# Routing phase rework: logits halves summed on the tensor engine, per-choice counting, five-part slot tables, and a reordered start of the first expert's operands

A Trainium2 kernel in raw Bass, reviewed for correctness before it was run.

## The reference

~~~python
import numpy as np
import jax
import jax.numpy as jnp
def _softmax(x, axis=-1):
    return jax.nn.softmax(x, axis=axis)
def _gelu(x):
    return jax.nn.gelu(x, approximate=True)
def _silu(x):
    return jax.nn.silu(x)
def _sigmoid(x):
    return jax.nn.sigmoid(x)
def _layernorm(x, axis=-1, eps=1e-05):
    m = jnp.mean(x, axis=axis, keepdims=True)
    v = jnp.var(x, axis=axis, keepdims=True)
    return (x - m) / jnp.sqrt(v + eps)
def _scatter_add(tgt, idx, src, axis=0):
    return tgt.at[idx].add(src)
def _segment_sum(src, seg, n):
    return jax.ops.segment_sum(src, seg, n)
kernel_name = 'mk_adaln_ffn_d1_seqx_r2_fff9f0'
def setup_inputs(seed: int=0):
    np.random.seed(seed)
    _w = jnp.asarray
    def _rec_inputs():
        import jax
        import jax.numpy as jnp
        _rk = jax.random.key(seed)
        x = -0.0003929 + 0.9999 * jax.random.normal(jax.random.fold_in(_rk, 1), (4, 1024, 512), jnp.float32)
        _lenS = 1024 - jax.random.randint(jax.random.fold_in(_rk, 7), (4,), 0, max(1, 1024 // 4) + 1, jnp.int32)
        _lenS2 = 1024 - jax.random.randint(jax.random.fold_in(_rk, 8), (4,), 0, max(1, 1024 // 4) + 1, jnp.int32)
        cond_256 = -0.0209273 + 1.04763 * jax.random.normal(jax.random.fold_in(_rk, 11), (4, 128), jnp.float32)
        return (x, cond_256)
    x, cond_256 = _rec_inputs()
    def _L0_cond_setup():
        import jax, jax.numpy as jnp
        import numpy as np
        EPS = 1e-08
        def hamilton(q1, q2):
            w1, x1, y1, z1 = (q1[..., i, :] for i in range(4))
            w2, x2, y2, z2 = (q2[..., i, :] for i in range(4))
            w = w1 * w2 - x1 * x2 - y1 * y2 - z1 * z2
            x = w1 * x2 + x1 * w2 + y1 * z2 - z1 * y2
            y = w1 * y2 - x1 * z2 + y1 * w2 + z1 * x2
            z = w1 * z2 + x1 * y2 - y1 * x2 + z1 * w2
            return jnp.stack([w, x, y, z], axis=-2)
        def _normalize(q):
            return q / jnp.sqrt(jnp.sum(q * q, axis=0, keepdims=True) + EPS)
        key = jax.random.key(seed)
        k1, k2, k3, k4 = jax.random.split(key, 4)
        B, T, d_model = (4, 2048, 512)
        quat_dim = d_model // 4
        x = jax.random.normal(k1, (B, T, d_model), dtype=jnp.float32)
        q_left = jax.random.normal(k2, (4, quat_dim), dtype=jnp.float32)
        q_right = jax.random.normal(k3, (4, quat_dim), dtype=jnp.float32)
        spectral_gate = jax.random.uniform(k4, (1, 1, 1, quat_dim), dtype=jnp.float32)
        return {'x': x, 'q_left': q_left, 'q_right': q_right, 'spectral_gate': spectral_gate}
    _L0_cond_all = _L0_cond_setup()
    _L0_cond_in = {k: v for k, v in _L0_cond_all.items() if k in ('q_right', 'spectral_gate')}
    del _L0_cond_all
    def _L0_ffn_setup():
        import jax, jax.numpy as jnp
        import numpy as np
        E = 8
        K = 2
        D = 512
        H = 2048
        CAP_FACTOR = 1.0
        key = jax.random.key(seed)
        ks = jax.random.split(key, 5)
        x = jax.random.normal(ks[0], (4, 1024, D), jnp.float32)
        gate_w = jax.random.normal(ks[1], (E, D), jnp.float32) * 0.02
        fc1_w = jax.random.normal(ks[2], (E, H, D), jnp.float32) * 0.02
        fc1_b = jnp.zeros((E, 1, H), jnp.float32)
        fc2_w = jax.random.normal(ks[3], (E, H, D), jnp.float32) * 0.02
        fc2_b = jnp.zeros((E, 1, D), jnp.float32)
        return {'x': x, 'gate_w': gate_w, 'fc1_w': fc1_w, 'fc1_b': fc1_b, 'fc2_w': fc2_w, 'fc2_b': fc2_b}
    _L0_ffn_all = _L0_ffn_setup()
    _L0_ffn_in = {k: v for k, v in _L0_ffn_all.items() if k in ('gate_w', 'fc1_w', 'fc1_b', 'fc2_w', 'fc2_b')}
    del _L0_ffn_all
    return {'x': x, 'cond_256': cond_256, 'L0_cond_q_right': _L0_cond_in['q_right'], 'L0_cond_spectral_gate': _L0_cond_in['spectral_gate'], 'L0_ffn_gate_w': _L0_ffn_in['gate_w'], 'L0_ffn_fc1_w': _L0_ffn_in['fc1_w'], 'L0_ffn_fc1_b': _L0_ffn_in['fc1_b'], 'L0_ffn_fc2_w': _L0_ffn_in['fc2_w'], 'L0_ffn_fc2_b': _L0_ffn_in['fc2_b']}
def reference(x, cond_256, L0_cond_q_right, L0_cond_spectral_gate, L0_ffn_gate_w, L0_ffn_fc1_w, L0_ffn_fc1_b, L0_ffn_fc2_w, L0_ffn_fc2_b):
    import jax
    import jax.numpy as jnp
    def _L0_cond_ref(x, q_left, q_right, spectral_gate):
        import jax, jax.numpy as jnp
        import numpy as np
        EPS = 1e-08
        def hamilton(q1, q2):
            w1, x1, y1, z1 = (q1[..., i, :] for i in range(4))
            w2, x2, y2, z2 = (q2[..., i, :] for i in range(4))
            w = w1 * w2 - x1 * x2 - y1 * y2 - z1 * z2
            x = w1 * x2 + x1 * w2 + y1 * z2 - z1 * y2
            y = w1 * y2 - x1 * z2 + y1 * w2 + z1 * x2
            z = w1 * z2 + x1 * y2 - y1 * x2 + z1 * w2
            return jnp.stack([w, x, y, z], axis=-2)
        def _normalize(q):
            return q / jnp.sqrt(jnp.sum(q * q, axis=0, keepdims=True) + EPS)
        B, T, d_model = x.shape
        quat_dim = d_model // 4
        x_quat = x.reshape(B, T, 4, quat_dim)
        x_spectral = jnp.fft.fft(x_quat, axis=1)
        x_filtered = jnp.fft.ifft(x_spectral * spectral_gate, axis=1).real.astype(x.dtype)
        q_left_n = _normalize(q_left)
        q_right_n = _normalize(q_right)
        conj_sign = jnp.array([1.0, -1.0, -1.0, -1.0], dtype=x.dtype)[:, None]
        q_right_conj = q_right_n * conj_sign
        x_right = hamilton(x_filtered, q_right_conj)
        x_rotated = hamilton(q_left_n, x_right)
        return x_rotated.reshape(B, T, d_model)
    def _L0_ffn_ref(x, gate_w, fc1_w, fc1_b, fc2_w, fc2_b):
        import jax, jax.numpy as jnp
        import numpy as np
        E = 8
        K = 2
        D = 512
        H = 2048
        CAP_FACTOR = 1.0
        B, S, Dm = x.shape
        xf = x.reshape(-1, Dm)
        N = xf.shape[0]
        cap = int(K * CAP_FACTOR * ((N + E - 1) // E))
        logits = xf @ gate_w.T
        scores = jax.nn.softmax(logits, axis=-1)
        topv, topi = jax.lax.top_k(scores, K)
        gates = topv / jnp.sum(topv, axis=-1, keepdims=True)
        offset = jnp.zeros((E,), jnp.int32)
        locs = []
        for j in range(K):
            mask = jax.nn.one_hot(topi[:, j], E, dtype=jnp.int32)
            loc_in = jnp.cumsum(mask, axis=0) - 1 + offset[None, :]
            locs.append(jnp.take_along_axis(loc_in, topi[:, j:j + 1], axis=1)[:, 0])
            offset = offset + mask.sum(axis=0)
        loc = jnp.stack(locs, axis=1)
        valid = loc < cap
        flat_idx = jnp.where(valid, topi * cap + loc, 0)
        w = valid.astype(xf.dtype)
        disp = jnp.zeros((E * cap, Dm), xf.dtype)
        disp = disp.at[flat_idx.reshape(-1)].add((xf[:, None, :] * w[:, :, None]).reshape(-1, Dm))
        de = disp.reshape(E, cap, Dm)
        h = jax.nn.relu(jnp.einsum('ecd,ehd->ech', de, fc1_w) + fc1_b)
        eo = jnp.einsum('ech,ehd->ecd', h, fc2_w) + fc2_b
        gathered = eo.reshape(E * cap, Dm)[flat_idx]
        out = jnp.sum(gathered * (gates * w)[:, :, None], axis=1)
        return out.reshape(B, S, Dm)
    x = x + _L0_ffn_ref(_L0_cond_ref(x, cond_256, L0_cond_q_right, L0_cond_spectral_gate), L0_ffn_gate_w, L0_ffn_fc1_w, L0_ffn_fc1_b, L0_ffn_fc2_w, L0_ffn_fc2_b)
    return x
_drawn_inputs = setup_inputs
def setup_inputs(seed=0):
    import zlib
    import numpy as np
    out = dict(_drawn_inputs(seed))
    spreads = {'L0_ffn_fc1_b': (0.0, 0.1), 'L0_ffn_fc2_b': (0.0, 0.1)}
    factors = {}
    for name, (base, spread) in spreads.items():
        noise = np.random.default_rng([zlib.crc32(name.encode()), seed]).standard_normal(out[name].shape)
        drawn = base * np.exp(spread * noise) if base else spread * noise
        out[name] = jnp.asarray(drawn.astype(out[name].dtype))
    for name, factor in factors.items():
        out[name] = (out[name] * factor).astype(out[name].dtype)
    return out
~~~

## The kernel before

This version passed the check below.

Parts that the change does not touch are left out, as marked.

~~~python
from contextlib import ExitStack
import concourse.bass as bass
from concourse import mybir
F32 = mybir.dt.float32
F32R = mybir.dt.float32r
I32 = mybir.dt.int32
BF16 = mybir.dt.bfloat16
ACT = mybir.ActivationFunctionType
ALU = mybir.AluOpType
X = mybir.AxisListType.X
ds = bass.ds
P = 128
def program(nc, x, cond, q_right, spectral, gate_w, fc1_w, fc1_b, fc2_w, fc2_b, out):
    B, S, D = x.shape
    E, H, _ = fc1_w.shape
    TOKENS = B * S
    TOPK = 2
    CAP = TOPK * (TOKENS // E)
    Q = D // P
    TJ = TOKENS // P
    HT = H // P
    SLAB = 512
    SB = SLAB // P
    BLOCKS = E * CAP // P
    GROUPS = HT // 2
    STEPS = 2 * HT
    UNIT = SLAB // 2
    XC = 4
    CHUNKS = TJ // XC
    XBUF = 4
    LAG = 3
    UNITS = CHUNKS * Q
    JH = TJ // 2
    BLK = 32
    W1_DMAS = P // BLK
    SKIP = 2 * TOKENS
    APART = 16
    A22, A11, A12, S1, S2, S3, S4 = range(7)
    B11, B21, T2, T3, T1, T4, B22 = range(7)
    FIRST_ORDER = (B11, B21, T2, T1, T3, T4, B22)
    NEXT_ORDER = (B11, T1, T2, B21, T3, T4, B22)
    BANK_C11, BANK_P5 = 1, 2
    EO = (4, 0)
    ROWS1 = 12
    KEPT = 3
    PHASE2 = (13, 14, 15, 12) + tuple(range(12))
    VERSIONS = STEPS - KEPT
# ... lines 48 to 54 left out
    slots_dram = nc.dram_tensor("slots_dram", [2, 2, P, D], F32, kind="Internal").ap()
    gates_dram = nc.dram_tensor("gates_dram", [TOKENS * E, 1], F32, kind="Internal").ap()
    ctx = ExitStack()
    with ctx:
        def sb(name, shape, dt=F32, where=ctx):
            return where.enter_context(nc.sbuf_tensor(name, shape, dt))
        def sem(name):
            return ctx.enter_context(nc.semaphore(name))
# ... lines 63 to 92 left out
        qn = sb("qn", [P, 2, Q], where=early)
        sign = sb("sign", [P, 2, Q, Q], where=early)
        spread = sb("spread", [P, 2, Q, Q], where=early)
        factor = sb("factor", [P, 2, Q, Q], where=early)
        rot_terms = sb("rot_terms", [P, Q, Q, Q], where=early)
        gwT = sb("gwT", [P, Q, E], where=early)
        grot = sb("grot", [P, Q, E], where=early)
        grot_terms = sb("grot_terms", [P, Q, E, Q], where=early)
        grot_hl = sb("grot_hl", [P, Q, 2 * E], F32R, where=early)
        lg = sb("lg", [P, TJ, E], where=early)
        j1 = sb("j1", [P, TJ], BF16, where=early)
        part_i = sb("part_i", [P, 1], I32, where=early)
        part_f = sb("part_f", [P, 1], where=early)
        first_i = sb("first_i", [P, E], I32, where=early)
        first_f = sb("first_f", [P, E], where=early)
        spaced = sb("spaced", [P, BLOCKS, 2], BF16, where=early)
        ones = sb("ones", [P, P], where=early)
        before = sb("before", [P, P], where=early)
        carry = sb("carry", [P, TOPK * E, TJ], where=early)
        dl = sb("dl", [P, TJ, E], where=early)
        ex = sb("ex", [P, TJ, E], where=early)
# ... lines 114 to 150 left out
        diag = rows[:, 0:2, :].rearrange("p b (k n) -> p (b k) n", n=P)
        x_upper = x_turned[:, :, :, :].rearrange("p b q n -> p (b q n)").rearrange("p (u j n) -> p u j n", u=2, j=Q)
        slab_rows = (rows[:, :, :], h1[:, ROWS1:ROWS1 + SB, :])
        ps = ctx.enter_context(nc.psum_tensor("ps", [P, 8, SLAB], F32))
        eo = ps[:, 0:Q, :]
        hp = ps[:, 4:6, :]
        wp_all = ps[:, 6, :]
        xp_all = ps[:, 7, :]
        xth = ps[:, :, :].rearrange("p a (b n) -> p (a b) n", b=2)
        logits_hl = xp_all.rearrange("p (j a e) -> p j a e", a=2, e=E)
        ahead_ps = hp[:, 0, 0:TOPK * E]
        token_ps = hp[:, 0, 0:2 * BLOCKS].rearrange("p (a q) -> p a q", a=2)
        small_ps = wp_all[:, 0:9]
        gw_ps = wp_all[:, 16:16 + Q * E]
        b1_ps = wp_all[:, P:P + E * HT]
        small_in, gw_in, b1_in = sem("small_in"), sem("gw_in"), sem("b1_in")
        x_in0 = [sem(f"x_in0_{q}") for q in range(Q)]
        x_in = [x_in0] + [[sem(f"x_in{c}_{n}") for n in range(2 if c == 1 else 1)] for c in range(1, CHUNKS)]
        x0_in = [sem(f"x0_in{b}") for b in range(2 * SB)]
        out_init = sem("out_init")
        w1_in = [sem(f"w1_in{t}") for t in range(2)]
# ... lines 172 to 212 left out
        def last_step(v):
            e, n = v // VERSIONS, v % VERSIONS
            return e * STEPS + (n if n < HT - KEPT else n + KEPT)
        def load_cut(eng, to, rows_128, arrived):
            cut = rows_128.rearrange("(hq r) (k dq c) -> dq r k hq c", r=BLK, k=Q, c=BLK)
            for dq in range(W1_DMAS):
                part = to[dq * BLK:(dq + 1) * BLK, :].rearrange("r (k hq c) -> r k hq c", k=Q, c=BLK)
                eng.dma_start(part, cut[dq]).then_inc(arrived, 16)
        def await_step(eng, N):
            if N % HT == HT - 1:
# ... lines 223 to 227 left out
        def _(sp):
            sp.dma_start(small[0:Q, :], cond).then_inc(small_in, 16)
            sp.dma_start(small[Q:2 * Q, :], q_right).then_inc(small_in, 16)
            sp.dma_start(small[2 * Q:2 * Q + 1, :], spectral.rearrange("a b c d -> (a b c) d")).then_inc(small_in, 16)
            sp.dma_start(gw_nat[:, :], gate_w).then_inc(gw_in, 16)
            for q in range(Q):
                sp.dma_start(x_all[:, 0:XC, q * P:(q + 1) * P], x_tiles[:, 0:XC, q * P:(q + 1) * P]).then_inc(x_in0[q], 16)
            for n in range(2):
                half = slice(n * D // 2, (n + 1) * D // 2)
                sp.dma_start(x_all[:, XC:2 * XC, half], x_tiles[:, XC:2 * XC, half]).then_inc(x_in[1][n], 16)
            for c in range(2, CHUNKS):
                tiles = slice(XC * c, XC * (c + 1))
                sp.dma_start(x_all[:, tiles, :], x_tiles[:, tiles, :]).then_inc(x_in[c][0], 16)
            sp.dma_start(b1_nat[:, :], fc1_b.rearrange("e a (t p) -> (e a t) p", p=P)).then_inc(b1_in, 16)
            def load_w1(G):
                for t in range(2):
                    if G:
                        sp.wait_ge(w1_T, 2 * (G - 1) + t + 1)
                    row = (2 * G + t) * P
                    load_cut(sp, w1_raw[:, t, :], w1_rows[row:row + P, :], w1_in[t])
            def load_w2(v):
                if v >= 3:
                    sp.wait_ge(w2_ready, v - 2)
                e, n = v // VERSIONS, v % VERSIONS
                row = (e * HT + (n if n < HT else PHASE2[n - HT + KEPT])) * P
                sp.dma_start(w2_raw[:, v % 3, :], w2_rows[row:row + P, :]).then_inc(w2_in[v % 3], 16)
            def cut_x(V):
                sp.wait_ge(cut_out[V % 2], 16 * (V // 2 + 1))
                for bb in range(2):
                    load_cut(sp, x_blk[:, V % 2 * 2 + bb, :], slots_dram[V % 2, bb], cut_in[V % 2])
            load_w1(0)
            for v in range(3):
                load_w2(v)
            for c in range(CHUNKS):
                tiles = slice(XC * c, XC * (c + 1))
                for arrived in x_in[c]:
                    sp.wait_ge(arrived, 16)
                sp.dma_start(out_tiles[:, tiles, :], x_all[:, tiles, :]).then_inc(out_init, 16)
            load_w1(1)
            load_w1(2)
            cut_x(0)
            cut_x(1)
            for e in range(E):
                last = e == E - 1
                for g in range(GROUPS):
                    G, N = e * GROUPS + g, e * STEPS + 2 * g
                    if not last and g == (2 if e else 4):
                        cut_x(4 * e + 3)
                    if e < E - 2 and g == (5 if e else 6):
                        cut_x(4 * e + 4)
                    if e < E - 2 and g == (6 if e else 7):
# ... lines 279 to 285 left out
                for tile in range(HT):
                    N = e * STEPS + HT + tile
# ... lines 288 to 292 left out
        def _(pool):
            chain = [0]
            def link(ins):
                chain[0] += 1
                ins.then_inc(pool_chain, 1)
                pool.wait_ge(pool_chain, chain[0])
            link(pool.memset(ident[:, :], 0.0))
            pool.affine_select(out=ident[:, :], in_=ident[:, :], compare_op=ALU.not_equal, fill=1.0, base=0,
                               pattern=[[-1, P]], channel_multiplier=1).then_inc(consts_ready, 1)
            link(pool.memset(sign[:, :, :, :], 1.0))
            NEGATIVE = (((0, 1), (0, 2), (0, 3), (1, 2), (2, 3), (3, 1)), ((1, 0), (1, 2), (2, 0), (2, 3), (3, 0), (3, 1)))
            for a in range(2):
                for i, j in NEGATIVE[a]:
                    ins = pool.memset(sign[:, a, i, j:j + 1], -1.0)
            ins.then_inc(signs_ready, 1)
            pool.iota(part_i[:, :], pattern=[[0, 1]], base=0, channel_multiplier=1)
            pool.iota(j1[:, :], pattern=[[1, TJ]], base=1, channel_multiplier=0, allow_small_or_imprecise_dtypes=True)
            pool.iota(first_i[:, :], pattern=[[-1, E]], base=E, channel_multiplier=0)
            pool.iota(expert_i[:, :], pattern=[[1, E], [0, BLOCKS // E]], base=0, channel_multiplier=0).then_inc(consts_ready, 1)
            pool.iota(spaced[:, :, :], pattern=[[APART, E], [1, BLOCKS // E], [0, 2]], base=0, channel_multiplier=0,
                      allow_small_or_imprecise_dtypes=True)
            pool.iota(value[:, :, :], pattern=[[1, P], [0, 2]], base=1, channel_multiplier=0,
                      allow_small_or_imprecise_dtypes=True)
            link(pool.memset(ones[:, :], 1.0))
            link(pool.memset(carry[:, :, :], 1.0))
            pool.memset(carry[:, :, 0:1], 0.0)
            pool.affine_select(out=before[:, :], in_=ones[:, :], compare_op=ALU.is_gt, fill=0.0, base=0,
                               pattern=[[1, P]], channel_multiplier=-1).then_inc(consts_ready, 1)
            mx, v2 = st[:, 0, :], st[:, 3, :]
            pool.wait_ge(masked, 1)
            pool.tensor_tensor(dl[:, :, :], score[:, :, :], mx.unsqueeze(2).to_broadcast([P, TJ, E]), ALU.subtract
                               ).then_inc(shifted, 1)
            pool.wait_ge(exps_ready, 1)
            link(pool.tensor_tensor(ex_sums[:, :, 0:4], ex[:, :, 0:4], ex[:, :, 4:8], ALU.add))
            link(pool.tensor_tensor(ex_sums[:, :, 4:6], ex_sums[:, :, 0:2], ex_sums[:, :, 2:4], ALU.add))
            pool.wait_ge(counts_ready, 1)
            pool.tensor_tensor(gate_parts[:, 0, :], v2, mx, ALU.subtract).then_inc(shifted, 1)
            link(pool.tensor_tensor(gate_parts[:, 2, :], ex_sums[:, :, 4], ex_sums[:, :, 5], ALU.add))
            pool.tensor_scalar(gate_parts[:, 2, :], gate_parts[:, 2, :], 1.0, None, ALU.add).then_inc(sums_made, 1)
            pool.indirect_dma_start(
                rows[:, SB - 1, :], None, x_rows,
                bass.IndirectOffsetOnAxis(ap=part_i[:, 0:1], axis=0)).then_inc(idle_in, 16)
            pool.wait_ge(idle_in, 16)
            pool.wait_ge(slots_ready, 1)
            for b in range(2 * SB):
                pool.indirect_dma_start(
                    x0_rows[:, b, :], None, x_rows,
                    bass.IndirectOffsetOnAxis(ap=gather_row[:, b:b + 1], axis=0)).then_inc(x0_in[b], 16)
            pool.wait_ge(tables_ready, 1)
            def make_gates():
# ... lines 343 to 348 left out
                link(ins)
                pool.tensor_tensor(gm[:, :, :], gm[:, :, :], wt[:, :, :], ALU.add).then_inc(gates_ready, 1)
                pool.wait_ge(gates_ready, 1)
                pool.dma_start(gates_dram.rearrange("(p j e) a -> p j (e a)", j=TJ, e=E), gm[:, :, :]).then_inc(gates_stored, 16)
            def gather_x(V):
# ... lines 354 to 356 left out
                for bb in range(2):
                    at = (V + 4) * 2 + bb
                    pool.indirect_dma_start(
                        to[:, bb, :], None, x_rows,
                        bass.IndirectOffsetOnAxis(ap=gather_row[:, at:at + 1], axis=0)).then_inc(blk_in[bb], 16)
            def store_x(V):
                to = x_blk[:, V % 2 * 2:V % 2 * 2 + 2, :]
# ... lines 364 to 369 left out
            def gather_gates(e):
                if e:
                    pool.wait_ge(gates_in, 16 * 2 * SB * e)
                for at in range(2 * SB * e, 2 * SB * (e + 1)):
                    pool.indirect_dma_start(
                        gates[:, at:at + 1], None, gates_dram,
                        bass.IndirectOffsetOnAxis(ap=gate_row[:, at:at + 1], axis=0)).then_inc(gates_in, 16)
            def gather_rows(s):
                for b in range(SB):
                    at = SB * s + b
                    pool.indirect_dma_start(
                        slab_rows[s % 2][:, b, :], None, out_rows,
                        bass.IndirectOffsetOnAxis(ap=gather_row[:, at:at + 1], axis=0)).then_inc(rows_in, 16)
            def scatter_rows(s):
                for b in range(SB):
                    at = SB * s + b
                    pool.wait_ge(sums_ready, at + 1)
                    pool.indirect_dma_start(
                        out_rows, bass.IndirectOffsetOnAxis(ap=scatter_row[:, at:at + 1], axis=0),
                        slab_rows[s % 2][:, b, :], None, bounds_check=TOKENS - 1, oob_is_err=False).then_inc(rows_out, 16)
                pool.wait_ge(rows_out, 16 * SB * (s + 1))
            def load_b2(e):
# ... lines 392 to 426 left out
        def _(act):
            act.wait_ge(squares_ready, 1)
            act.activation(nrm[:, 2:4], nrm[:, 0:2], ACT.Sqrt).then_inc(norms_ready, 1)
            def w1_high_parts(G, part):
                act.wait_ge(w1_T, 2 * (G + 1))
                if part == 0:
                    act.activation(w1c_hi[:, G, 0:3, :], w1t[:, 1:4, :], ACT.Copy).then_inc(w1a_hi_ready, 1)
                else:
                    act.wait_ge(w1_sums, 4 * (G + 1))
                    act.activation(w1c_hi[:, G, 3:7, :], w1t[:, 4:8, :], ACT.Copy).then_inc(w1_hi_ready, 1)
            def keep_logits(g):
                act.wait_ge(xT_used, Q * (g + 1))
                if g >= 2:
                    act.wait_ge(logits_T, g - 1)
                act.activation(logitsT[:, g % 2, :], hp[0:2 * E, g % 2, :], ACT.Copy).then_inc(logitsT_kept, 1)
            for u in range(UNITS):
                act.wait_ge(xT_ps, u + 1)
                if u >= XBUF:
                    act.wait_ge(xT_used, u - XBUF + 1)
                act.activation(xT_hi[:, u % XBUF, :], eo[:, u % Q, :], ACT.Copy).then_inc(xT_hi_ready, 1)
                if u % Q == Q - 1 and u >= Q:
                    keep_logits(u // Q - 1)
            keep_logits(CHUNKS - 1)
            w1_high_parts(0, 0)
            w1_high_parts(0, 1)
            act.wait_ge(consts_ready, 1)
            act.wait_ge(grot_ready, 1)
            for k in range(2 * Q):
                ins = act.activation(diag[:, k, :], ident[:, :], ACT.Copy, scale=rot[:, k // Q, k % Q:k % Q + 1])
            ins.then_inc(diag_ready, 1)
            act.wait_ge(shifted, 1)
            act.activation(ex[:, :, :], dl[:, :, :], ACT.Exp).then_inc(exps_ready, 1)
            act.wait_ge(b1_T, 1)
            act.activation(b1T[:, :], b1_ps, ACT.Copy).then_inc(b1_kept, 1)
            act.wait_ge(consts_ready, 2)
            act.wait_ge(part_ready, 1)
            for c in range(2 * TOPK):
                k, pairs = c // 2, slice(c % 2 * JH // 2, (c % 2 + 1) * JH // 2)
                act.wait_ge(hot_t_ready, c + 1)
                act.activation(hot_q[:, k, pairs, 1, :, :], hot_t[:, c % 2, :, :, :], ACT.Copy, scale=part_f[:, :]
                               ).then_inc(hots_p_ready, 1)
            act.wait_ge(shifted, 2)
            act.activation(gate_parts[:, 1, :], gate_parts[:, 0, :], ACT.Exp).then_inc(exps_ready, 1)
            def w1_high(G):
                act.wait_ge(w1_sums, 4 * (G + 1))
                if G >= 2:
                    act.wait_ge(p3_done, G - 1)
                act.activation(w1c_hi[:, G % 2, :, :], w1t[:, 1:8, :], ACT.Copy).then_inc(w1_hi_ready, 1)
            def w2_high(N):
                v = version(N)
                act.wait_ge(w2_in[v % 3], 16 * (v // 3 + 1))
                if v >= 3:
                    await_step(act, last_step(v - 3))
                act.activation(w2_hi[:, v % 3, :], w2_raw[:, v % 3, :], ACT.Copy).then_inc(w2_hi_ready, 1)
            def y_high(e, slot, made, src):
                act.wait_ge(rotated, rotated_by(e, 1, 3 if e else 6))
                if made:
                    act.wait_ge(yt_done, 4 * e + made)
                if e:
                    act.wait_ge(p3_done, GROUPS * e)
                act.activation(yc_hi[:, slot, :, :], src, ACT.Copy).then_inc(yc_hi_ready, 1)
            y11, y12 = yfull[:, 0:2, 0:SLAB], yfull[:, 0:2, SLAB:2 * SLAB]
            y21, y22 = yfull[:, 2:4, 0:SLAB], yfull[:, 2:4, SLAB:2 * SLAB]
            def first_term(src, to, parts=range(Q)):
                for i in parts:
                    act.activation(to(i), src, ACT.Copy, scale=rot[:, i, 0:1]).then_inc(y0_done, 1)
            def first_of_slab(e, t, parts):
                act.wait_ge(cut_T, 8 * (e - 1) + 4 * (t + 1))
# ... lines 495 to 516 left out
            def seed_eo(s, b):
                act.wait_ge(b2_in, 16 * (s // 2 + 1))
                act.activation(ps[:, EO[s % 2] + b, :], b2_bc[:, :], ACT.Copy).then_inc(eo_seeded, 1)
            act.wait_ge(slots_ready, 1)
            act.wait_ge(out_init, 16 * CHUNKS)
            w1_high_parts(1, 0)
            for u in range(4):
# ... lines 524 to 526 left out
                else:
                    act.activation(x_upper[:, u - 2, :, :].rearrange("p j n -> p (j n)"),
                                   ps[:, 2 * u:2 * u + 2, :].rearrange("p b n -> p (b n)"), ACT.Copy).then_inc(x_kept, 1)
                    act.wait_ge(x_kept, u - 1)
                    first_term(x_upper[:, u - 2, 0, :], lambda i: yfull[:, i, u * UNIT:(u + 1) * UNIT], (2, 3))
                if u == 0:
                    w1_high_parts(1, 1)
            act.wait_ge(rotated, rotated_by(0, 0, 6))
            act.activation(yc_hi[:, B11, :, :], y11, ACT.Copy).then_inc(yc_hi_ready, 1)
            act.activation(yc_hi[:, B21, :, :], y21, ACT.Copy).then_inc(yc_hi_ready, 1)
            seed_c11(0)
            y_high(0, T2, 2, y11)
            y_high(0, T1, 1, t1)
            y_high(0, T3, 3, y12)
            for e in range(E):
                last = e == E - 1
                for g in range(GROUPS):
                    G, N = e * GROUPS + g, e * STEPS + 2 * g
# ... lines 545 to 550 left out
                    if G:
                        act.wait_ge(c12_done, G)
                    act.activation(s2[:, :], running(G), ACT.Copy).then_inc(s2_ready, 1)
                    if G == 0:
                        y_high(0, T4, 4, y21)
# ... lines 556 to 566 left out
                    if G:
                        act.wait_ge(h_ready, N - (HT if g == 0 else 0))
                    act.activation(s3[:, :], running(G), ACT.Copy).then_inc(s3_ready, 1)
                    if G == 0:
                        keep_c11(N)
# ... lines 572 to 598 left out
                for tile in range(HT):
                    N = e * STEPS + HT + tile
# ... lines 601 to 630 left out
        def _(dve):
# ... lines 632 to 640 left out
            link(dve.tensor_reduce(nrm[:, 0:2], sq[:, :, :], X, ALU.add))
            dve.tensor_scalar(nrm[:, 0:2], nrm[:, 0:2], 1e-8, None, ALU.add).then_inc(squares_ready, 1)
            dve.wait_ge(norms_ready, 1)
            link(dve.reciprocal(nrm[:, 0:2], nrm[:, 2:4]))
# ... lines 645 to 647 left out
            MOVES = ((0, slice(0, 4), slice(0, 4)), (1, slice(0, 4, 2), slice(1, 4, 2)), (1, slice(1, 4, 2), slice(0, 4, 2)),
# ... lines 649 to 676 left out
            def sum_w1(G, n):
                if n == 0:
                    dve.wait_ge(w1_T, 2 * (G + 1))
                    dve.tensor_tensor(w1t[:, 4, :], w1t[:, 0, :], w1t[:, 1, :], ALU.add).then_inc(w1_sums, 1)
                    dve.tensor_tensor(w1t[:, 6, :], w1t[:, 2, :], w1t[:, 0, :], ALU.subtract).then_inc(w1_sums, 1)
                if n == 1:
                    dve.wait_ge(w1_sums, 4 * G + 1)
                    dve.tensor_tensor(w1t[:, 5, :], w1t[:, 4, :], w1t[:, 2, :], ALU.subtract).then_inc(w1_sums, 1)
                if n == 2:
                    dve.wait_ge(w1_sums, 4 * G + 3)
                    dve.tensor_tensor(w1t[:, 7, :], w1t[:, 3, :], w1t[:, 5, :], ALU.subtract).then_inc(w1_sums, 1)
            def w1_low_parts(G, part):
                if part == 0:
                    dve.wait_ge(w1a_hi_ready, G + 1)
# ... lines 691 to 697 left out
            for u in range(UNITS):
# ... lines 699 to 701 left out
                if u == 2 * Q:
                    dve.wait_ge(consts_ready, 2)
                    dve.tensor_copy(part_f[:, :], part_i[:, :]).then_inc(part_ready, 1)
                    dve.tensor_copy(first_f[:, :], first_i[:, :])
                    link(dve.tensor_copy(expert_f[:, :], expert_i[:, :]))
                if u in (20, 22):
                    turn_w1(0, (u // 2 - 10,))
                if u in (24, 26, 28):
                    sum_w1(0, u // 2 - 12)
            def per_e(ap):
                return ap.unsqueeze(2).to_broadcast([P, TJ, E])
            mx, v2, w1m, w2m = st[:, 0, :], st[:, 3, :], st[:, 4, :], st[:, 5, :]
            hot3 = hot[:, :, :, :].rearrange("p k e j -> p (k e) j")
            dve.wait_ge(logits_T, CHUNKS)
            link(dve.tensor_reduce(lg[:, :, :], logits_hl.rearrange("p j a e -> p j e a"), X, ALU.add))
            first_bc = first_f[:, :].unsqueeze(1).to_broadcast([P, TJ, E])
            for k, (v, w, from_) in enumerate(((mx, w1m, lg[:, :, :]), (v2, w2m, score[:, :, :]))):
                hot_k = hot[:, k, :, :].rearrange("p e j -> p j e")
                link(dve.reduce_max(v, from_, X))
                link(dve.tensor_tensor(wt[:, :, :], from_, per_e(v), ALU.is_equal))
                link(dve.tensor_tensor(wt[:, :, :], wt[:, :, :], first_bc, ALU.mult))
                link(dve.reduce_max(w, wt[:, :, :], X))
                link(dve.tensor_tensor(hot_k, wt[:, :, :], per_e(w), ALU.is_equal))
                if k == 0:
                    dve.scalar_tensor_tensor(score[:, :, :], hot_k, -1e30, lg[:, :, :], ALU.mult, ALU.add).then_inc(masked, 1)
                    dve.wait_ge(masked, 1)
            dve.wait_ge(consts_ready, 3)
            dve.tensor_tensor_scan(cnt[:, :, :].rearrange("p k j -> p (k j)"),
                                   carry[:, :, :].rearrange("p k j -> p (k j)"),
                                   hot[:, :, :, :].rearrange("p k e j -> p (k e j)"), 0.0, ALU.mult, ALU.add
                                   ).then_inc(counts_ready, 1)
            dve.tensor_scalar(base_kj[:, :, :], st[:, 4:6, :], -float(APART), float(E * APART), ALU.mult, ALU.add)
            dve.wait_ge(ahead_ready, 1)
            link(dve.tensor_tensor(cnt[:, :, :], cnt[:, :, :], ahead_ps.unsqueeze(2).to_broadcast([P, TOPK * E, TJ]), ALU.add))
            link(dve.tensor_tensor(loc[:, :, :], cnt[:, :, :], hot3, ALU.mult))
            link(dve.reduce_sum(place[:, :, :], loc[:, :, :].rearrange("p (k e) j -> p k j e", k=TOPK), X))
            link(dve.tensor_scalar(slot_t[:, :, :], place[:, :, :], -0.5 * (P + 1), 1.0 / P, ALU.add, ALU.mult))
            link(dve.tensor_scalar(block_f[:, :, :], slot_t[:, :, :], float(3 << 22), -float(3 << 22), ALU.add, ALU.add))
            dve.scalar_tensor_tensor(q_f[:, :, :], block_f[:, :, :], float(CAP // P), base_kj[:, :, :], ALU.min, ALU.add)
            link(dve.scalar_tensor_tensor(b_f[:, :, :], block_f[:, :, :], -float(P), place[:, :, :], ALU.mult, ALU.add))
            def of_pairs(ap, width):
                return ap.rearrange("p (m t) -> p m t", t=2).unsqueeze(2).to_broadcast([P, JH // 2, width, 2])
            for c in range(2 * TOPK):
                k, js = c // 2, slice(c % 2 * JH, (c % 2 + 1) * JH)
                pairs = slice(c % 2 * JH // 2, (c % 2 + 1) * JH // 2)
                numbers = value[:, :, :].unsqueeze(1).to_broadcast([P, JH // 2, P, 2])
                if c >= 2:
                    dve.wait_ge(hots_p_ready, c - 1)
                    dve.wait_ge(hots_ready, c - 1)
                blocks = spaced[:, :, :].unsqueeze(1).to_broadcast([P, JH // 2, BLOCKS, 2])
                dve.tensor_tensor(hot_t[:, c % 2, :, :, :], blocks, of_pairs(q_f[:, k, js], BLOCKS),
                                  ALU.is_equal).then_inc(hot_t_ready, 1)
                dve.tensor_tensor(hot_b[:, k, pairs, :, :], numbers, of_pairs(b_f[:, k, js], P), ALU.is_equal)
                dve.wait_ge(hot_t_ready, c + 1)
                dve.tensor_tensor(hot_q[:, k, pairs, 0, :, :], hot_t[:, c % 2, :, :, :], of_pairs(j1[:, js], BLOCKS),
                                  ALU.mult).then_inc(hots_ready, 1)
            w1_low_parts(0, 0)
            dve.wait_ge(hots_used, 2 * TOPK)
            link(dve.tensor_copy(j_part[:, :], token_ps[:, 0, :]))
            link(dve.scalar_tensor_tensor(token1[:, :], token_ps[:, 1, :], float(TJ), j_part[:, :], ALU.mult, ALU.add))
            dve.tensor_scalar(gather_row[:, :], token1[:, :], -1.0, 0.0, ALU.add, ALU.max).then_inc(slots_ready, 1)
            dve.tensor_scalar(gate_f[:, :], token1[:, :], -1.0, 0.0, ALU.add, ALU.max)
            link(dve.tensor_scalar(skip[:, :], token1[:, :], 0.0, float(SKIP), ALU.is_equal, ALU.mult))
            dve.scalar_tensor_tensor(gate_row[:, :], gate_f[:, :], float(E), expert_f[:, :], ALU.mult, ALU.add)
            dve.scalar_tensor_tensor(scatter_row[:, :], token1[:, :], -1.0, skip[:, :], ALU.add, ALU.add
                                     ).then_inc(tables_ready, 1)
            e2, total, s1, s2_, both = (gate_parts[:, n, :] for n in range(1, 6))
# ... lines 769 to 848 left out
            def low_of(N, full):
                dve.wait_ge(h_hi_ready, N + 1)
                dve.scalar_tensor_tensor(h_lo[:, N % 3, :], full, 0.0, h_hi[:, N % 3, :].bitcast(F32), ALU.max, ALU.subtract
                                         ).then_inc(h_ready, 1)
            def add_rows(s, blocks):
                dve.wait_ge(rows_in, 16 * SB * (s + 1))
                dve.wait_ge(gates_in, 16 * 2 * SB * (s // 2 + 1))
                for b in blocks:
                    at = SB * s + b
                    to = slab_rows[s % 2][:, b, :]
                    dve.wait_ge(eo_done, at + 1)
                    dve.scalar_tensor_tensor(to, ps[:, EO[s % 2] + b, :], gates[:, at:at + 1], to, ALU.mult, ALU.add
                                             ).then_inc(sums_ready, 1)
            turn_w1(1)
            sum_w1(1, 0)
            sum_w1(1, 1)
            sum_w1(1, 2)
            rotate_ps(0)
            w1_low_parts(1, 0)
            rotate_ps(1)
            rotate_half(2)
            y_low(0, B11, y11)
            y_low(0, B21, y21)
            rotate_half(3)
            for n in range(3):
                y_sum(0, n)
            y_low(0, T2, y11)
            y_low(0, T1, t1)
# ... lines 877 to 881 left out
            def keep_c22(G, bias):
                dve.wait_ge(p5_done, G + 1)
                dve.wait_ge(s3_ready, G + 1)
                dve.scalar_tensor_tensor(h1[:, 2 * (G % GROUPS) + 1, :], ps[:, BANK_P5, :], bias, s3[:, :],
                                         ALU.add, ALU.add).then_inc(c22_done, 1)
            def keep_c12(G, bias):
                dve.wait_ge(p3_done, G + 1)
                dve.wait_ge(s2_ready, G + 1)
                dve.scalar_tensor_tensor(h1[:, 2 * (G % GROUPS), :], ps[:, BANK_P5, :], bias, s2[:, :],
                                         ALU.add, ALU.add).then_inc(c12_done, 1)
            def low_of_c21(N):
                dve.wait_ge(h_hi_ready, N + 1)
# ... lines 894 to 910 left out
            for e in range(E):
                last = e == E - 1
                for g in range(GROUPS):
                    G, N = e * GROUPS + g, e * STEPS + 2 * g
# ... lines 915 to 954 left out
                for tile in range(HT):
                    N = e * STEPS + HT + tile
# ... lines 957 to 991 left out
        def _(pe):
            pe.wait_ge(consts_ready, 1)
            pe.wait_ge(small_in, 48)
            pe.wait_ge(gw_in, 16)
# ... lines 996 to 1003 left out
            def take_logits(u):
                bank = hp[0:2 * E, (u // Q) % 2, :]
                q = u % Q
                pe.wait_ge(xT_ready, u + 1)
                if q == 0 and u >= 2 * Q:
                    pe.wait_ge(logitsT_kept, u // Q - 1)
                pe.matmul(bank, grot_hl[:, q, :], xT_hi[:, u % XBUF, :], start=(q == 0), stop=False)
                pe.matmul(bank, grot_hl[:, q, :], xT_lo[:, u % XBUF, :], start=False, stop=(q == Q - 1)).then_inc(xT_used, 1)
            def turn_logits(g):
                pe.wait_ge(logitsT_kept, g + 1)
                for t in range(XC):
                    at = (g * XC + t) * 2 * E
                    ins = pe.transpose(xp_all[:, at:at + 2 * E], logitsT[:, g % 2, t * P:(t + 1) * P],
                                       ident[0:2 * E, 0:2 * E])
                ins.then_inc(logits_T, 1)
            for u in range(UNITS + LAG):
                if u < UNITS:
                    if u < Q:
                        pe.wait_ge(x_in0[u], 16)
                    elif u % Q == 0:
                        pe.wait_ge(x_in[u // Q][0], 16)
                    elif u == Q + Q // 2:
                        pe.wait_ge(x_in[1][1], 16)
                    for t in range(XC):
                        ins = pe.transpose(eo[:, u % Q, t * P:(t + 1) * P],
                                           x_all[:, (u // Q) * XC + t, (u % Q) * P:(u % Q + 1) * P], ident[:, :])
# ... lines 1030 to 1034 left out
                if u >= LAG:
                    take_logits(u - LAG)
                if u % Q == 1 and u >= 2 * Q:
                    turn_logits(u // Q - 2)
            turn_logits(CHUNKS - 1)
            pe.wait_ge(b1_in, 16)
            pe.transpose(b1_ps, b1_nat[:, :], ident[:, :]).then_inc(b1_T, 1)
            pe.wait_ge(consts_ready, 3)
            pe.wait_ge(counts_ready, 1)
            pe.matmul(ahead_ps, before[:, :], cnt[:, :, TJ - 1], start=True, stop=False)
            pe.matmul(ahead_ps[:, E:2 * E], ones[:, :], cnt[:, 0:E, TJ - 1], start=False, stop=True).then_inc(ahead_ready, 1)
            def idle(count):
                for n in range(count):
                    pe.matmul(ps[:, 7, :], w1c_hi[:, 0, A11, 0:P], w1c_hi[:, 0, S1:S3, :], start=True, stop=True)
            pe.wait_ge(w1_hi_ready, 1)
            pe.wait_ge(shifted, 1)
            idle(12)
            for c in range(2 * TOPK):
                pe.wait_ge(hots_ready, c + 1)
                pe.wait_ge(hots_p_ready, c + 1)
                for j in range(c % 2 * JH, (c % 2 + 1) * JH):
                    ins = pe.matmul(token_ps, hot_b[:, c // 2, j // 2, :, j % 2], hot_q[:, c // 2, j // 2, :, :, j % 2],
                                    start=(c == 0 and j == 0), stop=(c == 2 * TOPK - 1 and j == TJ - 1))
                ins.then_inc(hots_used, 1)
            idle(11)
            for b in range(2 * SB):
                if 0 < b < 2 * SB - 2:
                    idle(3)
                pe.wait_ge(x0_in[b], 16)
                for j in range(Q):
                    ins = pe.transpose(xth[:, 4 * (b // 2) + j, b % 2 * P:(b % 2 + 1) * P], x0_rows[:, b, j * P:(j + 1) * P], ident[:, :])
                ins.then_inc(x_T, 1)
            pe.wait_ge(diag_ready, 1)
# ... lines 1068 to 1172 left out
            for e in range(E):
                p1(e * GROUPS)
                p1(e * GROUPS + 1)
                for g in range(GROUPS):
                    G, N = e * GROUPS + g, e * STEPS + 2 * g
# ... lines 1178 to 1218 left out
_INS = ['x', 'cond_256', 'L0_cond_q_right', 'L0_cond_spectral_gate', 'L0_ffn_gate_w', 'L0_ffn_fc1_w',
        'L0_ffn_fc1_b', 'L0_ffn_fc2_w', 'L0_ffn_fc2_b']
def kernel(**inputs):
# ... lines 1222 to 1227 left out
    for name in _INS:
        a = _np.ascontiguousarray(inputs[name])
        arrays[f"in_{name}"] = a
        args.append(nc.dram_tensor(f"in_{name}", a.shape, _mybir.dt.from_np(a.dtype), kind="ExternalInput").ap())
    shape = tuple(inputs["x"].shape)
    args.append(nc.dram_tensor("out_0", shape, _mybir.dt.float32, kind="ExternalOutput").ap())
# ... lines 1234 to 1237 left out
~~~

## The change

The change shortens the chain from router logits to slot tables. The two halves of the split-precision logits are added by a small matmul against a doubled identity, so the vector engine reads finished logits from PSUM and the separate reduction is dropped. The running counts of the first choice are started before the second choice is found, and the last table part is cut in two so that the tensor engine finishes sooner. On the load side, the third W1 load now waits for the first token gathers, and one W1 low-part step moves ahead of the first rotation.

~~~diff
--- before.py
+++ after.py
@@ -30,8 +30,9 @@
     XBUF = 4
     LAG = 3
     UNITS = CHUNKS * Q
     JH = TJ // 2
+    PARTS = ((0, 0, JH), (0, JH, TJ), (1, 0, JH), (1, JH, TJ - JH // 2), (1, TJ - JH // 2, TJ))
     BLK = 32
     W1_DMAS = P // BLK
     SKIP = 2 * TOKENS
     APART = 16
@@ -98,9 +99,9 @@
         gwT = sb("gwT", [P, Q, E], where=early)
         grot = sb("grot", [P, Q, E], where=early)
         grot_terms = sb("grot_terms", [P, Q, E, Q], where=early)
         grot_hl = sb("grot_hl", [P, Q, 2 * E], F32R, where=early)
-        lg = sb("lg", [P, TJ, E], where=early)
+        both_parts = sb("both_parts", [2 * E, E], where=early)
         j1 = sb("j1", [P, TJ], BF16, where=early)
         part_i = sb("part_i", [P, 1], I32, where=early)
         part_f = sb("part_f", [P, 1], where=early)
         first_i = sb("first_i", [P, E], I32, where=early)
@@ -156,10 +157,10 @@
         hp = ps[:, 4:6, :]
         wp_all = ps[:, 6, :]
         xp_all = ps[:, 7, :]
         xth = ps[:, :, :].rearrange("p a (b n) -> p (a b) n", b=2)
-        logits_hl = xp_all.rearrange("p (j a e) -> p j a e", a=2, e=E)
-        ahead_ps = hp[:, 0, 0:TOPK * E]
+        logits_ps = xp_all[:, 0:TJ * E].rearrange("p (j e) -> p j e", e=E)
+        ahead_ps = [hp[:, k, 0:E] for k in range(TOPK)]
         token_ps = hp[:, 0, 0:2 * BLOCKS].rearrange("p (a q) -> p a q", a=2)
         small_ps = wp_all[:, 0:9]
         gw_ps = wp_all[:, 16:16 + Q * E]
         b1_ps = wp_all[:, P:P + E * HT]
@@ -263,8 +264,10 @@
                 for arrived in x_in[c]:
                     sp.wait_ge(arrived, 16)
                 sp.dma_start(out_tiles[:, tiles, :], x_all[:, tiles, :]).then_inc(out_init, 16)
             load_w1(1)
+            for arrived in x0_in:
+                sp.wait_ge(arrived, 16)
             load_w1(2)
             cut_x(0)
             cut_x(1)
             for e in range(E):
@@ -298,8 +301,10 @@
                 pool.wait_ge(pool_chain, chain[0])
             link(pool.memset(ident[:, :], 0.0))
             pool.affine_select(out=ident[:, :], in_=ident[:, :], compare_op=ALU.not_equal, fill=1.0, base=0,
                                pattern=[[-1, P]], channel_multiplier=1).then_inc(consts_ready, 1)
+            pool.wait_ge(consts_ready, 1)
+            pool.tensor_tensor(both_parts[:, :], ident[0:2 * E, 0:E], ident[0:2 * E, E:2 * E], ALU.add)
             link(pool.memset(sign[:, :, :, :], 1.0))
             NEGATIVE = (((0, 1), (0, 2), (0, 3), (1, 2), (2, 3), (3, 1)), ((1, 0), (1, 2), (2, 0), (2, 3), (3, 0), (3, 1)))
             for a in range(2):
                 for i, j in NEGATIVE[a]:
@@ -324,9 +329,9 @@
                                ).then_inc(shifted, 1)
             pool.wait_ge(exps_ready, 1)
             link(pool.tensor_tensor(ex_sums[:, :, 0:4], ex[:, :, 0:4], ex[:, :, 4:8], ALU.add))
             link(pool.tensor_tensor(ex_sums[:, :, 4:6], ex_sums[:, :, 0:2], ex_sums[:, :, 2:4], ALU.add))
-            pool.wait_ge(counts_ready, 1)
+            pool.wait_ge(counts_ready, 2)
             pool.tensor_tensor(gate_parts[:, 0, :], v2, mx, ALU.subtract).then_inc(shifted, 1)
             link(pool.tensor_tensor(gate_parts[:, 2, :], ex_sums[:, :, 4], ex_sums[:, :, 5], ALU.add))
             pool.tensor_scalar(gate_parts[:, 2, :], gate_parts[:, 2, :], 1.0, None, ALU.add).then_inc(sums_made, 1)
             pool.indirect_dma_start(
@@ -459,12 +464,12 @@
             act.wait_ge(b1_T, 1)
             act.activation(b1T[:, :], b1_ps, ACT.Copy).then_inc(b1_kept, 1)
             act.wait_ge(consts_ready, 2)
             act.wait_ge(part_ready, 1)
-            for c in range(2 * TOPK):
-                k, pairs = c // 2, slice(c % 2 * JH // 2, (c % 2 + 1) * JH // 2)
+            for c, (k, begin, end) in enumerate(PARTS):
                 act.wait_ge(hot_t_ready, c + 1)
-                act.activation(hot_q[:, k, pairs, 1, :, :], hot_t[:, c % 2, :, :, :], ACT.Copy, scale=part_f[:, :]
+                act.activation(hot_q[:, k, begin // 2:end // 2, 1, :, :], hot_t[:, c % 2, 0:(end - begin) // 2, :, :], ACT.Copy,
+                               scale=part_f[:, :]
                                ).then_inc(hots_p_ready, 1)
             act.wait_ge(shifted, 2)
             act.activation(gate_parts[:, 1, :], gate_parts[:, 0, :], ACT.Exp).then_inc(exps_ready, 1)
             def w1_high(G):
@@ -710,54 +715,54 @@
                     sum_w1(0, u // 2 - 12)
             def per_e(ap):
                 return ap.unsqueeze(2).to_broadcast([P, TJ, E])
             mx, v2, w1m, w2m = st[:, 0, :], st[:, 3, :], st[:, 4, :], st[:, 5, :]
-            hot3 = hot[:, :, :, :].rearrange("p k e j -> p (k e) j")
             dve.wait_ge(logits_T, CHUNKS)
-            link(dve.tensor_reduce(lg[:, :, :], logits_hl.rearrange("p j a e -> p j e a"), X, ALU.add))
             first_bc = first_f[:, :].unsqueeze(1).to_broadcast([P, TJ, E])
-            for k, (v, w, from_) in enumerate(((mx, w1m, lg[:, :, :]), (v2, w2m, score[:, :, :]))):
+            for k, (v, w, from_) in enumerate(((mx, w1m, logits_ps), (v2, w2m, score[:, :, :]))):
                 hot_k = hot[:, k, :, :].rearrange("p e j -> p j e")
                 link(dve.reduce_max(v, from_, X))
                 link(dve.tensor_tensor(wt[:, :, :], from_, per_e(v), ALU.is_equal))
                 link(dve.tensor_tensor(wt[:, :, :], wt[:, :, :], first_bc, ALU.mult))
                 link(dve.reduce_max(w, wt[:, :, :], X))
                 link(dve.tensor_tensor(hot_k, wt[:, :, :], per_e(w), ALU.is_equal))
                 if k == 0:
-                    dve.scalar_tensor_tensor(score[:, :, :], hot_k, -1e30, lg[:, :, :], ALU.mult, ALU.add).then_inc(masked, 1)
+                    dve.scalar_tensor_tensor(score[:, :, :], hot_k, -1e30, logits_ps, ALU.mult, ALU.add).then_inc(masked, 1)
                     dve.wait_ge(masked, 1)
-            dve.wait_ge(consts_ready, 3)
-            dve.tensor_tensor_scan(cnt[:, :, :].rearrange("p k j -> p (k j)"),
-                                   carry[:, :, :].rearrange("p k j -> p (k j)"),
-                                   hot[:, :, :, :].rearrange("p k e j -> p (k e j)"), 0.0, ALU.mult, ALU.add
-                                   ).then_inc(counts_ready, 1)
+                    dve.wait_ge(consts_ready, 3)
+                dve.tensor_tensor_scan(cnt[:, k * E:(k + 1) * E, :].rearrange("p e j -> p (e j)"),
+                                       carry[:, k * E:(k + 1) * E, :].rearrange("p e j -> p (e j)"),
+                                       hot[:, k, :, :].rearrange("p e j -> p (e j)"), 0.0, ALU.mult, ALU.add
+                                       ).then_inc(counts_ready, 1)
             dve.tensor_scalar(base_kj[:, :, :], st[:, 4:6, :], -float(APART), float(E * APART), ALU.mult, ALU.add)
-            dve.wait_ge(ahead_ready, 1)
-            link(dve.tensor_tensor(cnt[:, :, :], cnt[:, :, :], ahead_ps.unsqueeze(2).to_broadcast([P, TOPK * E, TJ]), ALU.add))
-            link(dve.tensor_tensor(loc[:, :, :], cnt[:, :, :], hot3, ALU.mult))
+            for k in range(TOPK):
+                of_k = slice(k * E, (k + 1) * E)
+                dve.wait_ge(ahead_ready, k + 1)
+                link(dve.tensor_tensor(cnt[:, of_k, :], cnt[:, of_k, :], ahead_ps[k].unsqueeze(2).to_broadcast([P, E, TJ]), ALU.add))
+                ins = dve.tensor_tensor(loc[:, of_k, :], cnt[:, of_k, :], hot[:, k, :, :], ALU.mult)
+            link(ins)
             link(dve.reduce_sum(place[:, :, :], loc[:, :, :].rearrange("p (k e) j -> p k j e", k=TOPK), X))
             link(dve.tensor_scalar(slot_t[:, :, :], place[:, :, :], -0.5 * (P + 1), 1.0 / P, ALU.add, ALU.mult))
             link(dve.tensor_scalar(block_f[:, :, :], slot_t[:, :, :], float(3 << 22), -float(3 << 22), ALU.add, ALU.add))
             dve.scalar_tensor_tensor(q_f[:, :, :], block_f[:, :, :], float(CAP // P), base_kj[:, :, :], ALU.min, ALU.add)
             link(dve.scalar_tensor_tensor(b_f[:, :, :], block_f[:, :, :], -float(P), place[:, :, :], ALU.mult, ALU.add))
-            def of_pairs(ap, width):
-                return ap.rearrange("p (m t) -> p m t", t=2).unsqueeze(2).to_broadcast([P, JH // 2, width, 2])
-            for c in range(2 * TOPK):
-                k, js = c // 2, slice(c % 2 * JH, (c % 2 + 1) * JH)
-                pairs = slice(c % 2 * JH // 2, (c % 2 + 1) * JH // 2)
-                numbers = value[:, :, :].unsqueeze(1).to_broadcast([P, JH // 2, P, 2])
+            for c, (k, begin, end) in enumerate(PARTS):
+                js, pairs, m = slice(begin, end), slice(begin // 2, end // 2), (end - begin) // 2
+                def of_pairs(ap, width):
+                    return ap.rearrange("p (m t) -> p m t", t=2).unsqueeze(2).to_broadcast([P, m, width, 2])
+                numbers = value[:, :, :].unsqueeze(1).to_broadcast([P, m, P, 2])
+                blocks = spaced[:, :, :].unsqueeze(1).to_broadcast([P, m, BLOCKS, 2])
+                table = hot_t[:, c % 2, 0:m, :, :]
                 if c >= 2:
                     dve.wait_ge(hots_p_ready, c - 1)
                     dve.wait_ge(hots_ready, c - 1)
-                blocks = spaced[:, :, :].unsqueeze(1).to_broadcast([P, JH // 2, BLOCKS, 2])
-                dve.tensor_tensor(hot_t[:, c % 2, :, :, :], blocks, of_pairs(q_f[:, k, js], BLOCKS),
-                                  ALU.is_equal).then_inc(hot_t_ready, 1)
+                dve.tensor_tensor(table, blocks, of_pairs(q_f[:, k, js], BLOCKS), ALU.is_equal).then_inc(hot_t_ready, 1)
                 dve.tensor_tensor(hot_b[:, k, pairs, :, :], numbers, of_pairs(b_f[:, k, js], P), ALU.is_equal)
                 dve.wait_ge(hot_t_ready, c + 1)
-                dve.tensor_tensor(hot_q[:, k, pairs, 0, :, :], hot_t[:, c % 2, :, :, :], of_pairs(j1[:, js], BLOCKS),
-                                  ALU.mult).then_inc(hots_ready, 1)
+                dve.tensor_tensor(hot_q[:, k, pairs, 0, :, :], table, of_pairs(j1[:, js], BLOCKS), ALU.mult
+                                  ).then_inc(hots_ready, 1)
             w1_low_parts(0, 0)
-            dve.wait_ge(hots_used, 2 * TOPK)
+            dve.wait_ge(hots_used, len(PARTS))
             link(dve.tensor_copy(j_part[:, :], token_ps[:, 0, :]))
             link(dve.scalar_tensor_tensor(token1[:, :], token_ps[:, 1, :], float(TJ), j_part[:, :], ALU.mult, ALU.add))
             dve.tensor_scalar(gather_row[:, :], token1[:, :], -1.0, 0.0, ALU.add, ALU.max).then_inc(slots_ready, 1)
             dve.tensor_scalar(gate_f[:, :], token1[:, :], -1.0, 0.0, ALU.add, ALU.max)
@@ -862,10 +867,10 @@
             turn_w1(1)
             sum_w1(1, 0)
             sum_w1(1, 1)
             sum_w1(1, 2)
+            w1_low_parts(1, 0)
             rotate_ps(0)
-            w1_low_parts(1, 0)
             rotate_ps(1)
             rotate_half(2)
             y_low(0, B11, y11)
             y_low(0, B21, y21)
@@ -1011,11 +1016,11 @@
                 pe.matmul(bank, grot_hl[:, q, :], xT_lo[:, u % XBUF, :], start=False, stop=(q == Q - 1)).then_inc(xT_used, 1)
             def turn_logits(g):
                 pe.wait_ge(logitsT_kept, g + 1)
                 for t in range(XC):
-                    at = (g * XC + t) * 2 * E
-                    ins = pe.transpose(xp_all[:, at:at + 2 * E], logitsT[:, g % 2, t * P:(t + 1) * P],
-                                       ident[0:2 * E, 0:2 * E])
+                    at = (g * XC + t) * E
+                    ins = pe.matmul(xp_all[:, at:at + E], logitsT[:, g % 2, t * P:(t + 1) * P], both_parts[:, :],
+                                    start=True, stop=True)
                 ins.then_inc(logits_T, 1)
             for u in range(UNITS + LAG):
                 if u < UNITS:
                     if u < Q:
@@ -1040,22 +1045,24 @@
             pe.wait_ge(b1_in, 16)
             pe.transpose(b1_ps, b1_nat[:, :], ident[:, :]).then_inc(b1_T, 1)
             pe.wait_ge(consts_ready, 3)
             pe.wait_ge(counts_ready, 1)
-            pe.matmul(ahead_ps, before[:, :], cnt[:, :, TJ - 1], start=True, stop=False)
-            pe.matmul(ahead_ps[:, E:2 * E], ones[:, :], cnt[:, 0:E, TJ - 1], start=False, stop=True).then_inc(ahead_ready, 1)
+            pe.matmul(ahead_ps[1], ones[:, :], cnt[:, 0:E, TJ - 1], start=True, stop=False)
+            pe.matmul(ahead_ps[0], before[:, :], cnt[:, 0:E, TJ - 1], start=True, stop=True).then_inc(ahead_ready, 1)
+            pe.wait_ge(counts_ready, 2)
+            pe.matmul(ahead_ps[1], before[:, :], cnt[:, E:2 * E, TJ - 1], start=False, stop=True).then_inc(ahead_ready, 1)
             def idle(count):
                 for n in range(count):
                     pe.matmul(ps[:, 7, :], w1c_hi[:, 0, A11, 0:P], w1c_hi[:, 0, S1:S3, :], start=True, stop=True)
             pe.wait_ge(w1_hi_ready, 1)
             pe.wait_ge(shifted, 1)
             idle(12)
-            for c in range(2 * TOPK):
+            for c, (k, begin, end) in enumerate(PARTS):
                 pe.wait_ge(hots_ready, c + 1)
                 pe.wait_ge(hots_p_ready, c + 1)
-                for j in range(c % 2 * JH, (c % 2 + 1) * JH):
-                    ins = pe.matmul(token_ps, hot_b[:, c // 2, j // 2, :, j % 2], hot_q[:, c // 2, j // 2, :, :, j % 2],
-                                    start=(c == 0 and j == 0), stop=(c == 2 * TOPK - 1 and j == TJ - 1))
+                for j in range(begin, end):
+                    ins = pe.matmul(token_ps, hot_b[:, k, j // 2, :, j % 2], hot_q[:, k, j // 2, :, :, j % 2],
+                                    start=(c == 0 and j == 0), stop=(c == len(PARTS) - 1 and j == TJ - 1))
                 ins.then_inc(hots_used, 1)
             idle(11)
             for b in range(2 * SB):
                 if 0 < b < 2 * SB - 2:
~~~

## The check

The check is the build for the chip, then a run in the instruction-level simulator with its race detector on. The run must end, and the outputs must be finite and agree with the reference within bounds. The ways it can end:

A. it passes
B. a data race: two accesses to the same memory (SBUF, PSUM or DRAM) that nothing orders, a PSUM bank conflict among them
C. a semaphore race: a wait that different increments can meet, or an increment or clear that is not ordered with a wait and can change what the wait sees
D. deadlock or hang: instructions wait on each other for ever, whether the build finds the cycle, the simulator stops, or the run times out
E. NaN or inf turns up in an output or on the way
F. wrong values: finite, but they differ from the reference by more than the check allows
G. a read of memory that was never written or still holds another tile's data, or an access out of bounds
H. the build refuses the kernel: no space, an operand or instruction that the hardware rules do not allow, or a check of the builder such as low-precision accumulation
I. the chip stops the program with an error

## The review, before the run

**`both_parts`.** The GpSimd add has no increment of its own and comes after the `consts_ready` increment that PE waits for at its start. That makes its order against the matmul in `turn_logits` the first suspicion.
- Later Pool work ends in `ins.then_inc(signs_ready, 1)`. The rotation signs feed `rot` and then `grot_hl`.
- PE cannot run `take_logits` without `grot_hl`, and `turn_logits(g)` waits for `logitsT_kept`, which follows `xT_used`. The order is therefore transitive.
- The kernel already relies on a later Pool increment covering earlier Pool work: the iota of `part_i` is signalled by the iota of `expert_i`.
- `pool.wait_ge(consts_ready, 1)` protects the read of `ident`.

**Logits values.** K is 16, and row r of `both_parts` is 1 at r mod 8, so each output is hi + lo. Columns are `(g*XC+t)*E`, at most 248 to 255, which matches `xp_all[:, 0:TJ*E]` with TJ = 32. Every matmul has `start=True` and nothing accumulates; the cleared written-bits leave neighbouring data intact, as in the earlier packed transposes. An fp32 matmul with N = 8 already exists in the `ones` product.

**Bank 7.** DVE now reads it in three instructions instead of one. The last is the `score` operation, which increments `masked`. Pool waits for `masked` and then increments `shifted`, and PE's `idle(12)` waits for `shifted` 1 before it writes bank 7. Each DVE instruction has one PSUM tensor input, which the Trainium skill's PSUM page allows.

**Banks 4 and 5.** `ahead_ps` is now `hp[:, 0, 0:8]` and `hp[:, 1, 0:8]`.
- ACT's last reads of both banks come before `logitsT_kept` 8, which PE waits for in `turn_logits(7)`.
- The `ones` product opens bank 5, the first `before` product runs whole in bank 4, and the second `before` product adds in bank 5. A `start=True` clears only its own bank.
- DVE reads bank 4 after `ahead_ready` 1 while PE may write bank 5, so there is no conflict.
- The first `token_ps` matmul waits for `hots_ready` 1, which follows both DVE reads.

**`cnt`.** DVE overwrites `cnt[:, 0:8]` after `ahead_ready` 1. Both PE reads of that half are issued no later than the matmul carrying that increment. The second half is read before `ahead_ready` 2. Each scan restarts at j = 0 through `carry`, so splitting it leaves the counts unchanged. The closing `link(ins)` covers both `loc` writes, since DVE completes in order.

**`counts_ready`.** It now reaches 2. Pool reads `v2` and waits for 2; PE waits for 1, then 2.

**PARTS.** The spans are (0,0,16), (0,16,32), (1,0,16), (1,16,24) and (1,24,32). They cover every j once for each choice, and all bounds are even.
- `m` is 8, 8, 8, 4, 4, and ACT slices `hot_t` to the same length.
- At c = 4, buffer 0 was last used by c = 2. DVE waits for `hots_p_ready` 3 and `hots_ready` 3, which is correct.
- PE increments `hots_used` five times, and DVE waits for `len(PARTS)`.
- `start` and `stop` fall on the first and last matmul.

**SP wait on `x0_in`.** Those gathers need `slots_ready` and `idle_in`, and neither needs `load_w1(2)` or anything later on SP. `load_w1(1)` and the `out_init` stores are issued before the wait. There is no cycle.

**`w1_low_parts(1, 0)` before `rotate_ps(0)`.** It waits for `w1a_hi_ready` 2. ACT gives that after `slots_ready`, `out_init` and `w1_T` 4, all independent of the rotation. `turn_w1(1)` and the sums already precede it on DVE.

**Numerics.** The sum has the same two terms with zeros added. The comparisons use the same stored values that produced the maximum.

**Least trust.** Replacing `lg` (1 KiB per partition) with a 32-byte tensor shifts the later `early` tensors, and later-phase tensors may reuse that space. The visible early tensors after it (`j1`, `spaced`, `carry`, `dl`, `ex` among them) have their last use ordered before `slots_ready` or the x0 gathers. The parts left out could still hold a pair that is close, or a remaining use of `lg`, `hot3` or an old count of four.

Chances: A 83%, B 6%, C 1%, D 2%, E 1%, F 3%, G 2%, H 2%, I 0%.

Forecast: A

## The result

The version passed the check. It also gave the right result on a Trainium2 chip.

## An earlier try

An earlier version of this change failed with a data race:

~~~text
RaceCondition: Single-core race (core 0)
WRITE(cnt) without proper synchronization with prior op READ(cnt) which is PE instruction #241, but this WRITE is only synchronized with PE instructions through #240.
Prior Instruction I-9067 :  PE Matmult out=[dt.float32@ps_set+2560:[[4096, 128], [1, 8]]] in=[dt.float32@cnt_set+31:[[512, 128], [32, 8]], dt.float32@ones_set:[[128, 128], [1, 128]]] start_tensor_calc=True stop_tensor_calc=False tile_size=(128, 128) tile_position=(0, 0) 
Current Instruction I-5542 : DVE TensorTensor wait:S[ahead_ready]>=1 out=[dt.float32@cnt_set:[[512, 128], [1, 256]]] in=[dt.float32@cnt_set:[[512, 128], [1, 256]], dt.float32@ps_set+2048:[[4096, 128], [1, 8], [0, 32]]] op=AluOpType.add  update:S[dve_chain]++1
~~~

From that version to this one:

~~~diff
--- before.py
+++ after.py
@@ -1040,20 +1040,20 @@
                 if u >= LAG:
                     take_logits(u - LAG)
                 if u % Q == 1 and u >= 2 * Q:
                     turn_logits(u // Q - 2)
             turn_logits(CHUNKS - 1)
             pe.wait_ge(b1_in, 16)
             pe.transpose(b1_ps, b1_nat[:, :], ident[:, :]).then_inc(b1_T, 1)
             pe.wait_ge(consts_ready, 3)
             pe.wait_ge(counts_ready, 1)
+            pe.matmul(ahead_ps[1], ones[:, :], cnt[:, 0:E, TJ - 1], start=True, stop=False)
             pe.matmul(ahead_ps[0], before[:, :], cnt[:, 0:E, TJ - 1], start=True, stop=True).then_inc(ahead_ready, 1)
-            pe.matmul(ahead_ps[1], ones[:, :], cnt[:, 0:E, TJ - 1], start=True, stop=False)
             pe.wait_ge(counts_ready, 2)
             pe.matmul(ahead_ps[1], before[:, :], cnt[:, E:2 * E, TJ - 1], start=False, stop=True).then_inc(ahead_ready, 1)
             def idle(count):
                 for n in range(count):
                     pe.matmul(ps[:, 7, :], w1c_hi[:, 0, A11, 0:P], w1c_hi[:, 0, S1:S3, :], start=True, stop=True)
             pe.wait_ge(w1_hi_ready, 1)
             pe.wait_ge(shifted, 1)
             idle(12)
             for c, (k, begin, end) in enumerate(PARTS):
~~~

## Which parts matter

Each of these was run through the same check:

- the change without its part at lines 751 to 867 (from `blocks = spaced[:, :, :].unsqueeze(1).to_broadcast([P, JH // 2, BLOCKS`) of the kernel before: was refused by the build ("AssertionError: tensor_tensor free size mismatch: AP[0] has 1024 elements per partition, AP[2] has 512 elements per partition /   line 1243, in kernel: program(nc, *args) /   line 635, in program: @block.vector")

## Why

**`cnt` between PE and DVE decides the case.** The vector engine adds the offsets into `cnt[:, of_k, :]` in place. For k = 0 that is columns 0 to 255, after `dve.wait_ge(ahead_ready, k + 1)`, a wait for 1. Two matmuls read column 31 of each of those eight rows: the `ones` product and the first `before` product. Only the `before` product carries an increment.

The version issues `pe.matmul(ahead_ps[1], ones[:, :], cnt[:, 0:E, TJ - 1], start=True, stop=False)` first. TensorE matmuls complete in issue order, so `ahead_ready` at 1 covers both reads.

The earlier try issued the `ones` product after that increment, and the detector refused it. The `READ(cnt)` came from PE instruction #241, while the write was ordered only "through #240". Its operands identify it: `ones_set`, and output at 2560 = 5 × 512, bank 5. The diff from that try to this version moves that one line, and this version passed. The pair of runs settles the point.

**Two groups in flight.** `ahead_ps = [hp[:, k, 0:E] for k in range(TOPK)]` puts the choices in banks 4 and 5. Bank 5's group stays open across the `start=True` matmul into bank 4. The Trainium skill's PSUM page says such a start clears written-bits over its whole bank. In one bank, the last `before` product would therefore overwrite the `ones` product instead of adding to it (not run). Separate banks also let the vector engine read bank 4 while PE writes bank 5.

**`counts_ready`.** Two scans now raise it to 2. GpSimd reads `v2`, which the second trip writes, so its wait became `pool.wait_ge(counts_ready, 2)`. A wait left at 1 would not order that read after the write (not run).

**Five parts.** The last two spans hold 8 tiles, so m = 4. With the table code left in its old form the build refused: 1024 against 512 elements. These are 8 × 64 × 2 and 4 × 64 × 2, the full `hot_t` buffer against a half-length part. The operands must thus be cut to the length of the part, as the slice `hot_t[:, c % 2, 0:m, :, :]` is. That run stopped at the build, so it shows nothing about the other lines it left out. One of them is `dve.wait_ge(hots_used, len(PARTS))`; a wait of 4 would let the read of `token_ps` start before the fifth part ends (not run).

**Bank 7.** The logits are now read by DVE instructions through the one that writes `score`. That instruction raises `masked`; GpSimd then raises `shifted`; PE waits for `shifted` before `idle(12)` writes the bank.

**`both_parts`.** Row r has its 1 at column r mod 8, so the matmul gives high + low. The add has no increment; by the review's reading, its order against PE comes from later GpSimd increments and the chain to `grot_hl`. Parts of that chain are left out above; the passing run with the detector is the evidence that the add is ordered before PE's read, not of the link that orders it.

**New waits.** The gathers behind `x0_in` need nothing that SP issues after the new wait. The run ended, so neither this wait nor the earlier `w1_low_parts(1, 0)` closes a cycle.

**Not settled.** No run isolates the new logits matmul, the SP wait or the moved low part. Nothing shown says whether the version is faster.

## On a chip

The version gave the right result on a Trainium2 chip, so the fp32 sum of the logit halves and the two-bank accumulation held there on that run. By the Trainium skill's PSUM page, one group's start clearing another's written-bits gives wrong numbers with no error, and only a comparison against a reference catches it. How many chip runs were made, and with which inputs, is not shown.

## The review in hindsight

The forecast was right. The deciding step was the `cnt` item: "Both PE reads of that half are issued no later than the matmul carrying that increment." That is the property the earlier try lacked, and the review checked issue order against the increment, not merely the presence of a wait.

The review named the space freed by `lg` and the parts left out as the place of least trust; the printed code could not settle that doubt, and the run passed. The earlier try shows that the matmul order before `ahead_ready` was where a one-line move meant failure; the review had settled that item correctly from the printed code.

One limit remains. The `both_parts` item states that the signs "feed `rot` and then `grot_hl`" without a quoted line. The waiter on `signs_ready` is among the lines left out, so this link was inferred; the run shows that the add is ordered before PE's read, but not through which link.

## What to carry to other kernels

When one increment is split into several so that a consumer can start earlier, list every read of the buffer the consumer will overwrite. Check that each such read on the signalling engine is issued no later than the instruction carrying the increment the consumer waits for, including a read that belongs to a different accumulation group, and that the engine completes its instructions in issue order, as TensorE does its matmuls. A read by another engine or a DMA is not covered by that issue order: check its ordering separately; it may come through a chain of waits, as from `masked` to `shifted` here. Where a second group opens while the first is unfinished, give it its own PSUM bank. When equal parts become unequal, slice every buffer to the length of the part and recount each wait on the number of parts.
